# A change to a kernel

A Trainium2 kernel in raw Bass. Each change is traced through the code before it is run; then its result is given, and at the end why.

## The kernel

This version passes the check below. Parts that the changes do not touch are left out, as marked.

~~~python
from contextlib import ExitStack
import numpy as np
import concourse.bass as bass
from concourse import mybir
F32 = mybir.dt.float32
F32R = mybir.dt.float32r
ALU = mybir.AluOpType
ACT = mybir.ActivationFunctionType
AX_X = mybir.AxisListType.X
B, C, HH, WW = 4, 192, 32, 32
N = HH * WW
P = 128
CH = C // 2
GROUP = C // 32
PD, QK = 48, 16
QKV = 2 * QK + PD
NKT = N // P
HB = N // 2
QB = N // 4
C6 = C // 6
HD = C // 8
EPS = 1e-5
PW = WW + 2
UW = WW + 18
SP2 = 64
SPN = SP2 + PD
MASKED = -1e30
FILLS = 8
FIRST = {
    "ident": (P, P), "gavg": (CH, CH), "center": (PD, CH), "mean48": (PD, 1), "ones": (P, CH),
    "e48": (PD + 1, 1), "ln_w": (PD, 1), "ln_b": (PD, 1), "wqkvT": (PD, QKV),
    "bn1": (QKV, 4), "wproj": (CH, 2 * C), "bn2": (CH, 8),
}
SECOND = {
# ... lines 35 to 37 left out
    "w_ci1": (P, P), "b_ci1": (P, 1), "w_ci2a": (CH, 3 * C6), "b_ci2a": (P, 1),
    "ci2cT": (P, C6), "w_ci2b": (P, 14), "ci2cT_rep": (C6, P), "b_ci2b": (C6, 1), "b_ci2c": (P, 1),
    "wcoT": (P, C), "half_biases": (CH, 4), "w_spi": (CH, 2 * SPN), "b_spi": (SPN, 1),
    "w_spdw": (SPN, 9), "b_spdw": (SPN, 1), "w_spo": (SPN, C), "w_pr": (CH, 2 * C), "b_pr": (CH, 2),
}
def place(blocks, start):
    at = {}
    for name, (parts, cols) in blocks.items():
        at[name] = (parts, start, cols)
        start += cols
    return at, start
AT1, N1 = place(FIRST, 0)
AT2, NW = place(SECOND, N1)
AT = {**AT1, **AT2}
class Signal:
    def __init__(self, sem, per, before=0):
        self.sem, self.per, self.before = sem, per, before
    def at(self, b, k):
        return b * self.per + (k + self.before)
def build(nc, x, params, out):
    with ExitStack() as ctx:
        def sb(name, shape, dt=F32):
            return ctx.enter_context(nc.sbuf_tensor(name, shape, dt))
        def psum(name, shape):
            return ctx.enter_context(nc.psum_tensor(name, shape, F32))
        def sem(name):
            return ctx.enter_context(nc.semaphore(name))
        def sig(name, per, before=0):
            return Signal(sem(name), per, before)
        psA = psum("psA", [P, N])
        psB = psum("psB", [P, N])
        psO = psum("psO", [P, HB])
        R = [psum(f"psR{i}", [P, HB]) for i in range(3)]
        wt = sb("wt", [P, NW])
        def par(name):
            parts, off, cols = AT[name]
            return wt[0:parts, off:off + cols]
        def par2(name):
            return par(name).rearrange("p (h c) -> p h c", h=2)
        ident, ones = par("ident"), par("ones")
# ... lines 78 to 80 left out
        isd1 = sb("isd1", [QKV, 1])
        inv1 = sb("inv1", [QKV, 1])
        sh1 = sb("sh1", [QKV, 1])
        wl = sb("wl", [QKV, PD + 1])
        q3w = sb("q3w", [PD + 1, CH])
        k3w = sb("k3w", [PD + 1, CH])
        v1w = sb("v1w", [PD + 1, PD + 1])
        var2 = sb("var2", [CH, 2])
        isd2 = sb("isd2", [CH, 2])
        inv2 = sb("inv2", [CH, 2])
# ... lines 91 to 98 left out
        xt = sb("xt", [CH, 2, N])
# ... lines 100 to 104 left out
        gvar = [sb(f"gvar_{i}", [CH, 2]) for i in range(2)]
        gr = [sb(f"gr_{i}", [CH, 2]) for i in range(2)]
        gb = [sb(f"gb_{i}", [CH, 2]) for i in range(2)]
        xa = sb("xa", [PD, N])
        sq = sb("sq", [PD, N])
        pv8 = sb("pv8", [P, NKT])
        rT = sb("rT", [P, NKT])
        dg = sb("dg", [P, NKT, P])
        rb = sb("rb", [PD, N])
        xn = sb("xn", [64, N])
        qs = sb("qs", [P, N], F32R)
        ks = sb("ks", [P, N], F32R)
        vt = sb("vt", [P, NKT, PD + 1])
        nm = sb("nm", [P, NKT])
        nmr = sb("nmr", [P, NKT, 2], F32R)
        pT = [sb(f"pT{i}", [P, N]) for i in range(2)]
        osb = sb("osb", [PD + 1, N])
        xm = sb("xm", [CH, 2, N])
        x2 = sb("x2", [CH, 2, N])
        X = sb("X", [CH + 1, 2, N])
# ... lines 125 to 157 left out
        spp = sb("spp", [SPN, PW, PW])
        dd = sb("dd", [SPN, N])
        gl = sb("gl", [SPN, N])
        gmul = gl
        th = sb("th", [CH, 2, N])
        uu = sb("uu", [CH, 2, N])
        zz = uu
        oo = sb("oo", [CH, 2, N])
        s_w1, s_w2 = sem("params1_loaded"), sem("params2_loaded")
        s_fill, s_rows = sem("constants_filled"), sem("rows_of_ones")
        s_isd = sem("setup_rsqrt")
        s_ln = sem("lnmat_ready")
        s_su_pe = sem("setup_products")
        s_su = sem("setup_vector_steps")
        x_in = sig("x_in", 16)
        gst = [sig(f"channel_stats_{i}", 7) for i in range(2)]
        gav = [sig(f"group_means_{i}", 1) for i in range(2)]
        gmm = [sig(f"group_steps_{i}", 4) for i in range(2)]
        grr = [sig(f"group_rstd_{i}", 1) for i in range(2)]
        xa_s = sig("attended_normed", 1)
        xm_s = sig("relu_normed", 2)
        xc_s = sig("centered", 1)
        sq_s = sig("squares", 1)
# ... lines 181 to 185 left out
        rb_s = sig("rstd_rows_copied", 1)
        xn_s = sig("layer_normed", 1)
# ... lines 188 to 190 left out
        vt_s = sig("vT_copied", 1)
# ... lines 192 to 195 left out
        st_s = sig("scores_t", NKT)
        ex_s = sig("exps", NKT)
        pvd_s = sig("pv_done", NKT)
        oc_s = sig("attn_out_copied", 2)
        dn_s = sig("denominators", 1)
        dr_s = sig("denominators_inverted", 1)
        db_s = sig("denominator_rows", 1)
        xo_s = sig("attn_relu", 1)
        y_s = sig("proj1", 2)
        x2_s = sig("block1_out", 2)
        X_s = sig("normed2", 2)
# ... lines 207 to 248 left out
        spe_s = sig("sp_in_padded", 2)
        df_s = sig("sp_first_tap", 1)
        dv_s = sig("sp_conv", 16)
        gl_s = sig("gelu", 1)
        gu_s = sig("gelu_times_x2", 1)
        spo_s = sig("sp_out_product", 4)
        th_s = sig("spatial_tanh", 4)
        ap_s = sig("attended_product", 4)
# ... lines 257 to 263 left out
        def row(name):
            _, off, cols = AT[name]
            return wt[CH:CH + 1, off:off + cols]
        def halves(ps):
            return [ps[:, 0:HB], ps[:, HB:N]]
# ... lines 269 to 272 left out
            def load_x(b):
                sp.dma_start(xt[:], x[b].rearrange("h c n -> c h n")).then_inc(x_in.sem, 16)
# ... lines 275 to 303 left out
        def _(pe):
            mm = nc.tensor.matmul
            def setup():
                pe.wait_ge(s_w1, 16)
                pe.wait_ge(s_ln, 2)
                mm(psA[0:QKV, 0:PD + 1], par("wqkvT"), lnmat[:], start=True, stop=True).then_inc(s_su_pe, 1)
                pe.wait_ge(s_su, 8)
                mm(psB[0:PD + 1, 0:QKV], wl[:], ident[0:QKV, 0:QKV], start=True, stop=True).then_inc(s_su_pe, 1)
                wp = par2("wproj")
                for k in range(2):
                    for h in range(2):
                        last = mm(psA[0:CH, k * C + h * CH:k * C + (h + 1) * CH], wp[:, h, k * CH:(k + 1) * CH],
                                  dinv2[:, h, :], start=True, stop=True)
                last.then_inc(s_su_pe, 1)
            def setup2():
                pe.wait_ge(s_w2, 16)
                wv, wd = par2("wv"), par2("wdw1T")
                for jh in range(2):
                    for h in range(2):
                        last = mm(R[0][0:CH, jh * C:(jh + 1) * C], wv[:, h, jh * CH:(jh + 1) * CH],
                                  wd[:, h, :], start=(h == 0), stop=(h == 1))
                last.then_inc(s_su_pe, 1)
                mm(R[1][:, 0:1], par("ci2cT_rep"), par("b_ci2b"), start=True, stop=True).then_inc(s_su_pe, 1)
            def group_means(i, b, ps):
                pe.wait_ge(gst[i].sem, gst[i].at(b, 7))
                mm(ps[0:CH, 0:16], par("gavg"), mv[i][:].rearrange("p s k -> p (s k)"),
                   start=True, stop=True).then_inc(gav[i].sem, 1)
            def center(b):
                pe.wait_ge(xa_s.sem, xa_s.at(b, 1))
                for n in range(2):
                    last = mm(psA[0:CH, n * HB:(n + 1) * HB], par("center"), xa[:, n * HB:(n + 1) * HB],
                              start=True, stop=True)
                last.then_inc(xc_s.sem, 1)
            def pixel_var(b):
                pe.wait_ge(sq_s.sem, sq_s.at(b, 1))
                for t in range(NKT):
                    last = mm(psB[:, t:t + 1], sq[:, t * P:(t + 1) * P], par("mean48"), start=True, stop=True)
                last.then_inc(var_s.sem, 1)
            def spread(b, k, done):
                pe.wait_ge(dg_s.sem, dg_s.at(b, k))
                for n in range(2):
                    last = mm(psB[0:PD, n * HB:(n + 1) * HB], ones[:, 0:PD], dg[:, n * 4:(n + 1) * 4, :],
                              start=True, stop=True)
                last.then_inc(done.sem, 1)
            def qk_product(b, k):
                pe.wait_ge(xn_s.sem, xn_s.at(b, 1))
                w, ps = ((q3w, psB), (k3w, psA))[k]
                for n in range(2):
                    last = mm(ps[0:CH, n * HB:(n + 1) * HB], w[:], xn[0:PD + 1, n * HB:(n + 1) * HB],
                              start=True, stop=True)
                last.then_inc(qkp_s.sem, 1)
            def v_product(b):
                for t in range(NKT):
                    last = mm(psO[:, t * 64:t * 64 + PD + 1], xn[0:PD + 1, t * P:(t + 1) * P], v1w[:],
                              start=True, stop=True)
                last.then_inc(qkp_s.sem, 1)
            def score_rows(b, t):
                if t == 0:
                    pe.wait_ge(qk_s.sem, qk_s.at(b, 2))
                    pe.wait_ge(ql_s.sem, ql_s.at(b, 2))
                if t >= 2:
                    pe.wait_ge(nm_s.sem, nm_s.at(b, t - 1))
                ps = (psA, psB)[t % 2]
                for n in range(2):
                    last = mm(ps[:, n * HB:(n + 1) * HB], qs[0:CH, t * P:(t + 1) * P],
                              ks[0:CH, n * HB:(n + 1) * HB], start=True, stop=True)
                last.then_inc(mx_s.sem, 1)
# ... lines 371 to 385 left out
            def pv(b, t):
                if t == 0:
                    pe.wait_ge(vt_s.sem, vt_s.at(b, 1))
                pe.wait_ge(ex_s.sem, ex_s.at(b, t + 1))
                for n in range(2):
                    last = mm(psO[64 * n:64 * n + PD + 1, :], vt[:, t, :], pT[t % 2][:, n * HB:(n + 1) * HB],
                              start=(t == 0), stop=(t == NKT - 1))
                last.then_inc(pvd_s.sem, 1)
            def denominators(b):
                pe.wait_ge(oc_s.sem, oc_s.at(b, 2))
                for t in range(NKT):
                    last = mm(psA[:, t:t + 1], osb[:, t * P:(t + 1) * P], par("e48"), start=True, stop=True)
                last.then_inc(dn_s.sem, 1)
            def proj1(b, h):
                pe.wait_ge(xo_s.sem, xo_s.at(b, 1))
                ps = (psA, psB)[h]
                for n in range(2):
                    for k in range(2):
                        last = mm(ps[0:CH, n * HB:(n + 1) * HB], wp2[:, k, h * CH:(h + 1) * CH],
                                  xm[:, k, n * HB:(n + 1) * HB], start=(k == 0), stop=(k == 1))
                last.then_inc(y_s.sem, 1)
# ... lines 407 to 495 left out
            def ci1_product(c):
                pe.wait_ge(t4_s.sem, t4_s.at(c, 1))
                mm(R[0][:, 0:1], par("w_ci1"), tsum[:], start=True, stop=True).then_inc(cip_s.sem, 1)
# ... lines 499 to 534 left out
                              start=(k == 0), stop=(k == 1))
                last.then_inc(spi_s.sem, 1)
            def sp_out(c, k):
                pe.wait_ge(gu_s.sem, gu_s.at(c, 1))
                n, h = divmod(k, 2)
                if k >= 2:
                    pe.wait_ge(th_s.sem, th_s.at(c, k - 1))
                mm(R[1 + h][0:CH, :], par("w_spo")[SP2:SPN, h * CH:(h + 1) * CH],
                   gmul[SP2:SPN, n * HB:(n + 1) * HB], start=True, stop=True).then_inc(spo_s.sem, 1)
            def attended(c, k):
                n, h = divmod(k, 2)
                if k == 0:
                    pe.wait_ge(mte_s.sem, mte_s.at(c, 1))
                    pe.wait_ge(gt_s.sem, gt_s.at(c, 2))
                elif k < 3:
                    pe.wait_ge(th_s.sem, th_s.at(c, k + 2))
                else:
                    pe.wait_ge(uu_s.sem, uu_s.at(c, 1))
                ps = R[k % 3]
                mm(ps[0:CH, :], wmt[0:CH + 1, 0, h * CH:(h + 1) * CH], X[0:CH + 1, 0, n * HB:(n + 1) * HB],
                   start=True, stop=False)
                mm(ps[0:CH, :], wmt[0:CH, 1, h * CH:(h + 1) * CH], X[0:CH, 1, n * HB:(n + 1) * HB],
                   start=False, stop=False)
                mm(ps[0:CH, :], wco[:, h * CH:(h + 1) * CH], pr4[:, n * HB:(n + 1) * HB],
                   start=False, stop=True).then_inc(ap_s.sem, 1)
# ... lines 560 to 650 left out
            def both(c, b):
                block2(c)
                block1(b)
# ... lines 654 to 667 left out
        def _(dve):
            v = nc.vector
            def setup():
                v.memset(ks[CH:CH + 2, :].bitcast(F32), 1.0).then_inc(s_rows, 1)
                v.memset(X[CH:CH + 1, :, :], 1.0).then_inc(s_rows, 1)
                dve.wait_ge(s_rows, 2)
                dve.wait_ge(s_fill, 1)
                dve.wait_ge(s_w1, 16)
                v.tensor_scalar(lnmat[:, 0:PD], ident[0:PD, 0:PD], par("ln_w"), None, ALU.mult).then_inc(s_ln, 1)
                v.tensor_copy(lnmat[:, PD:PD + 1], par("ln_b")).then_inc(s_ln, 1)
                v.tensor_scalar(var1[:], bn1[:, 3:4], EPS, None, ALU.add).then_inc(s_su, 1)
                v.tensor_scalar(var2[:], bn2[:, 3, :], EPS, None, ALU.add).then_inc(s_su, 1)
                dve.wait_ge(s_isd, 2)
                v.tensor_tensor(inv1[:], bn1[:, 0:1], isd1[:], ALU.mult).then_inc(s_su, 1)
                v.tensor_tensor(inv2[:], bn2[:, 0, :], isd2[:], ALU.mult).then_inc(s_su, 1)
                dve.wait_ge(s_su, 4)
                dve.wait_ge(s_su_pe, 1)
                v.tensor_scalar(wl[:], psA[0:QKV, 0:PD + 1], inv1[:, 0:1], None, ALU.mult).then_inc(s_su, 1)
                for h in range(2):
                    v.tensor_scalar(dinv2[:, h, :], ident[0:CH, 0:CH], inv2[:, h:h + 1], None, ALU.mult)
                v.tensor_tensor(bias2[:], bn2[:, 2, :], inv2[:], ALU.mult)
                v.scalar_tensor_tensor(sh1[:], bn1[:, 2:3], inv1[:, 0:1], bn1[:, 1:2], ALU.mult, ALU.subtract).then_inc(s_su, 1)
                dve.wait_ge(s_su, 6)
                v.tensor_tensor(bias2[:], bn2[:, 1, :], bias2[:], ALU.subtract).then_inc(s_su, 1)
                v.tensor_tensor(wl[:, PD:PD + 1], wl[:, PD:PD + 1], sh1[:], ALU.subtract).then_inc(s_su, 1)
                v.memset(q3w[:], 0.0)
                v.memset(k3w[:], 0.0)
                v.tensor_copy(v1w[:, PD:PD + 1], par("e48")).then_inc(s_ln, 1)
                dve.wait_ge(s_ln, 3)
                dve.wait_ge(s_su_pe, 2)
                for j in range(3):
                    v.tensor_scalar(q3w[:, 32 * j:32 * j + QK], psB[0:PD + 1, 0:QK], QK ** -0.5, None, ALU.mult)
                    v.tensor_copy(k3w[:, 32 * j:32 * j + QK], psB[0:PD + 1, QK:2 * QK])
                v.tensor_copy(v1w[:, 0:PD], psB[0:PD + 1, 2 * QK:QKV])
                dve.wait_ge(s_su_pe, 3)
                v.tensor_copy(wp2[:], psA[0:CH, 0:2 * C].rearrange("p (k c) -> p k c", k=2)).then_inc(s_su, 1)
            def setup2():
                dve.wait_ge(s_w2, 16)
                dve.wait_ge(s_su_pe, 5)
                v.tensor_copy(wc1[0:CH, :, :], R[0][0:CH, 0:2 * C].rearrange("p (h c) -> p h c", h=2)).then_inc(s_su, 1)
                v.tensor_tensor(bci2[:], R[1][:, 0:1], par("b_ci2c"), ALU.add).then_inc(s_su, 1)
                v.tensor_tensor(wb[:], par("ci2cT").unsqueeze(1).broadcast_to([P, 14, C6]),
                                par("w_ci2b").unsqueeze(2).broadcast_to([P, 14, C6]), ALU.mult).then_inc(s_su, 1)
                v.tensor_scalar(hbias[:], par("half_biases"), 0.5, None, ALU.mult).then_inc(s_su, 1)
                v.tensor_scalar(wph[:], par2("w_pr"), 0.5, None, ALU.mult).then_inc(s_su, 1)
                v.tensor_copy(wc1[CH:CH + 1, 0, :], row("row_dw1_b"))
                v.tensor_copy(wmt[CH:CH + 1, 0, :], row("row_cp_out_b"))
                v.tensor_copy(wmc[CH:CH + 1, 0, :], row("row_cp_in_b")).then_inc(s_su, 1)
# ... lines 716 to 741 left out
            def diagonals(b, k, src):
                v.tensor_tensor(dg[:], ident.unsqueeze(1).broadcast_to([P, NKT, P]),
                                src[:].unsqueeze(2).broadcast_to([P, NKT, P]), ALU.mult).then_inc(dg_s.sem, 1)
            def pixel_var(b):
                dve.wait_ge(var_s.sem, var_s.at(b, 1))
                v.tensor_scalar(pv8[:], psB[:, 0:NKT], EPS, None, ALU.add).then_inc(pv_s.sem, 1)
            def rstd_diagonals(b):
                dve.wait_ge(rT_s.sem, rT_s.at(b, 1))
                diagonals(b, 1, rT)
            def layer_norm(b):
                dve.wait_ge(rb_s.sem, rb_s.at(b, 1))
                v.tensor_tensor(xn[0:PD, :], psA[0:PD, :], rb[:], ALU.mult).then_inc(xn_s.sem, 1)
            def q_low(b):
                dve.wait_ge(qk_s.sem, qk_s.at(b, 1))
                v.tensor_tensor(qs[32:64, :], psB[32:64, :], qs[32:64, :].bitcast(F32), ALU.subtract).then_inc(ql_s.sem, 1)
            def k_low(b):
                dve.wait_ge(qk_s.sem, qk_s.at(b, 2))
                v.tensor_tensor(ks[64:96, :], psA[64:96, :], ks[64:96, :].bitcast(F32), ALU.subtract).then_inc(ql_s.sem, 1)
            def v_copy(b):
                dve.wait_ge(qkp_s.sem, qkp_s.at(b, 3))
                v.tensor_copy(vt[:], psO[:].rearrange("p (t c) -> p t c", c=64)[:, :, 0:PD + 1]).then_inc(vt_s.sem, 1)
            def row_max(b, t):
                dve.wait_ge(mx_s.sem, mx_s.at(b, t + 1))
                v.tensor_reduce(nm[:, t:t + 1], (psA, psB)[t % 2][:], AX_X, ALU.max, negate=True).then_inc(nm_s.sem, 1)
            def split_max(b):
                dve.wait_ge(nm_s.sem, nm_s.at(b, NKT))
                v.tensor_copy(nmr[:, :, 0], nm[:]).then_inc(nm_s.sem, 1)
                dve.wait_ge(nm_s.sem, nm_s.at(b, NKT + 1))
                v.tensor_tensor(nmr[:, :, 1], nm[:], nmr[:, :, 0].bitcast(F32), ALU.subtract).then_inc(nm_s.sem, 1)
            def attn_out(b):
                dve.wait_ge(pvd_s.sem, pvd_s.at(b, NKT))
                v.tensor_copy(osb[:, HB:N], psO[64:64 + PD + 1, :]).then_inc(oc_s.sem, 1)
            def denominator_diagonals(b):
                dve.wait_ge(dn_s.sem, dn_s.at(b, 1))
                v.reciprocal(rT[:], psA[:, 0:NKT]).then_inc(dr_s.sem, 1)
                dve.wait_ge(dr_s.sem, dr_s.at(b, 1))
                diagonals(b, 2, rT)
            def attn_relu(b):
                dve.wait_ge(db_s.sem, db_s.at(b, 1))
                dve.wait_ge(xm_s.sem, xm_s.at(b, 2))
                v.scalar_tensor_tensor(xm[0:PD, 0, :], osb[0:PD, :], 0.0, psB[0:PD, :], ALU.max, ALU.mult).then_inc(xo_s.sem, 1)
            def block1_out(b, h):
                dve.wait_ge(y_s.sem, y_s.at(b, h + 1))
                v.scalar_tensor_tensor(x2[:, h, :], (psA, psB)[h][0:CH, :], bias2[:, h:h + 1], xt[:, h, :],
                                       ALU.add, ALU.add).then_inc(x2_s.sem, 1)
# ... lines 787 to 791 left out
            def gram_copy(c):
                dve.wait_ge(gp_s.sem, gp_s.at(c, 1))
                v.tensor_copy(gram[:], R[0][0:CH, 0:2 * C].rearrange("p (h c) -> p h c", h=2)).then_inc(ge_s.sem, 1)
            def times_w(c):
                dve.wait_ge(tue_s.sem, tue_s.at(c, 2))
                v.tensor_tensor(prd[:], tu[:], par2("wqkT"), ALU.mult).then_inc(prd_s.sem, 1)
            def clamp_norms(c):
                dve.wait_ge(kn_s.sem, kn_s.at(c, 1))
                v.tensor_scalar(nrm[:], R[0][0:CH, 0:4], 1e-24, None, ALU.max).then_inc(nrm_s.sem, 1)
# ... lines 801 to 825 left out
            def copy_wma(c):
                dve.wait_ge(mp_s.sem, mp_s.at(c, 1))
                v.tensor_copy(wma[:], R[1][0:CH, 0:2 * C].rearrange("p (h c) -> p h c", h=2)).then_inc(mae_s.sem, 1)
            def copy_wmc(c):
                dve.wait_ge(mp_s.sem, mp_s.at(c, 3))
                v.tensor_copy(wmc[0:CH, :, :], R[2][0:CH, 0:2 * C6].rearrange("p (h c) -> p h c", h=2)).then_inc(mce_s.sem, 1)
# ... lines 832 to 848 left out
            def gate_one(c):
                dve.wait_ge(gt_s.sem, gt_s.at(c, 2))
                v.tensor_scalar(gate2[:], gate[:], 1.0, None, ALU.add).then_inc(g2_s.sem, 1)
# ... lines 852 to 861 left out
            def sp_conv(c, k):
                tap, p = k // 2 + 1, k % 2
                dy, dx = divmod(tap, 3)
                if tap > 1:
                    dve.wait_ge(dv_s.sem, dv_s.at(c, k - 1))
                else:
                    dve.wait_ge(df_s.sem, df_s.at(c, 1))
                acc = dd[:, p * HB:(p + 1) * HB].rearrange("p (y x) -> p y x", x=WW)
                v.scalar_tensor_tensor(acc, spp[:, 16 * p + dy:16 * p + dy + 16, dx:dx + WW],
                                       par("w_spdw")[:, tap:tap + 1], acc, ALU.mult, ALU.add).then_inc(dv_s.sem, 1)
            def gelu_product(c):
                dve.wait_ge(gl_s.sem, gl_s.at(c, 1))
                v.tensor_tensor(gmul[SP2:SPN, :], gl[SP2:SPN, :], dd[SP2:SPN, :], ALU.mult).then_inc(gu_s.sem, 1)
            def gate_attended(c, k):
                n, h = divmod(k, 2)
                dve.wait_ge(ap_s.sem, ap_s.at(c, k + 1))
                dve.wait_ge(th_s.sem, th_s.at(c, k + 1))
                v.scalar_tensor_tensor(uu[:, h, n * HB:(n + 1) * HB], th[:, h, n * HB:(n + 1) * HB], 1.0,
                                       R[k % 3][0:CH, :], ALU.add, ALU.mult).then_inc(uu_s.sem, 1)
# ... lines 881 to 894 left out
            def block1(b):
# ... lines 896 to 910 left out
                row_max(b, 6)
                row_max(b, 7)
                split_max(b)
                attn_out(b)
                denominator_diagonals(b)
                attn_relu(b)
                block1_out(b, 0)
                block1_out(b, 1)
            def block2(c):
# ... lines 920 to 964 left out
                sp_conv(c, 13)
                sp_conv(c, 14)
                sp_conv(c, 15)
                gelu_product(c)
                gate_attended(c, 0)
                gate_attended(c, 1)
                gate_attended(c, 2)
# ... lines 972 to 996 left out
        def _(act):
            a = nc.scalar.activation
            ID = ACT.Identity
            def normed1(b):
                act.wait_ge(gmm[0].sem, gmm[0].at(b, 4))
                a(xa[:], xt[0:PD, 0, :], ID, bias=gb[0][0:PD, 0:1], scale=gr[0][0:PD, 0:1]).then_inc(xa_s.sem, 1)
            def squares(b):
                act.wait_ge(xc_s.sem, xc_s.at(b, 1))
                a(sq[:], psA[0:PD, :], ACT.Square).then_inc(sq_s.sem, 1)
            def relu_normed(b, h):
                a(xm[:, h, :], xt[:, h, :], ACT.Relu, bias=gb[0][:, h:h + 1],
                  scale=gr[0][:, h:h + 1]).then_inc(xm_s.sem, 1)
            def rstd_rows(b):
                act.wait_ge(rbp_s.sem, rbp_s.at(b, 1))
                a(rb[:], psB[0:PD, :], ACT.Copy).then_inc(rb_s.sem, 1)
            def q_high(b):
                act.wait_ge(qkp_s.sem, qkp_s.at(b, 1))
                a(qs[0:CH, :], psB[0:CH, :], ACT.Copy).then_inc(qk_s.sem, 1)
            def k_high(b):
                act.wait_ge(qkp_s.sem, qkp_s.at(b, 2))
                a(ks[0:CH, :], psA[0:CH, :], ACT.Copy).then_inc(qk_s.sem, 1)
            def max_copy(b):
                act.wait_ge(tm_s.sem, tm_s.at(b, 1))
                a(qs[CH:CH + 2, :], psB[0:2, :], ACT.Copy).then_inc(qm_s.sem, 1)
            def exps(b, t):
                act.wait_ge(st_s.sem, st_s.at(b, t + 1))
                if t >= 2:
                    act.wait_ge(pvd_s.sem, pvd_s.at(b, t - 1))
                a(pT[t % 2][:], (psA, psB)[t % 2][:], ACT.Exp).then_inc(ex_s.sem, 1)
            def attn_out(b):
                act.wait_ge(pvd_s.sem, pvd_s.at(b, NKT))
                a(osb[:, 0:HB], psO[0:PD + 1, :], ACT.Copy).then_inc(oc_s.sem, 1)
            def residual(c, h):
                a(xr[:, h, :], x2[:, h, :], ID, bias=par("b_pr")[:, h:h + 1]).then_inc(xr_s.sem, 1)
            def pad_conv1(c, k):
                h, n = divmod(k, 2)
                act.wait_ge(c1_s.sem, c1_s.at(c, k + 1))
                a(cp[:, h, 1 + 16 * n:17 + 16 * n, 1:1 + WW],
                  R[(1, 2, 0, 1)[k]][0:CH, :].rearrange("p (y x) -> p y x", x=WW), ACT.Copy).then_inc(ce_s.sem, 1)
            def conv2_first(c, h):
                act.wait_ge(ce_s.sem, ce_s.at(c, 2 * h + 2))
# ... lines 1038 to 1077 left out
            def pad_sp(c, n):
                act.wait_ge(spi_s.sem, spi_s.at(c, n + 1))
                a(spp[:, 1 + 16 * n:17 + 16 * n, 1:1 + WW],
                  R[1 + n][0:SPN, :].rearrange("p (y x) -> p y x", x=WW), ID,
                  bias=par("b_spi")).then_inc(spe_s.sem, 1)
            def sp_first(c):
                act.wait_ge(spe_s.sem, spe_s.at(c, 2))
                a(dd[:].rearrange("p (y x) -> p y x", x=WW), spp[:, 0:HH, 0:WW], ID, bias=par("b_spdw"),
                  scale=par("w_spdw")[:, 0:1]).then_inc(df_s.sem, 1)
            def gelu(c):
                act.wait_ge(dv_s.sem, dv_s.at(c, 16))
                a(gl[SP2:SPN, :], dd[0:PD, :], ACT.Gelu).then_inc(gl_s.sem, 1)
            def spatial_tanh(c, k):
                n, h = divmod(k, 2)
                act.wait_ge(spo_s.sem, spo_s.at(c, k + 1))
                a(th[:, h, n * HB:(n + 1) * HB], R[1 + h][0:CH, :], ACT.Tanh, scale=0.5,
                  bias=hbias[:, h:h + 1]).then_inc(th_s.sem, 1)
            def block1(b):
                normed1(b)
# ... lines 1097 to 1112 left out
            def block2(c):
# ... lines 1114 to 1134 left out
                pad_sp(c, 0)
                pad_sp(c, 1)
                sp_first(c)
                gelu(c)
                spatial_tanh(c, 0)
                spatial_tanh(c, 1)
                spatial_tanh(c, 2)
# ... lines 1142 to 1202 left out
def constants():
    k = np.arange(CH)
    same_group = (k[:, None] // GROUP) == (k[None, :] // GROUP)
    same_head = (k[:, None] // HD) == (k[None, :] // HD)
    e48 = np.zeros((PD + 1, 1), np.float32)
    e48[PD] = 1.0
    return {
        "ident": np.eye(P), "gavg": same_group / (4 * GROUP), "center": np.pad(np.eye(PD) - 1.0 / PD, ((0, 0), (0, CH - PD))),
        "mean48": np.full((PD, 1), 1.0 / PD), "ones": np.ones((P, CH)), "e48": e48,
        "mask": np.where(same_head, 0.0, MASKED),
    }
def pack(p):
    f = {k: np.asarray(v) for k, v in p.items()}
    l0 = {k[8:]: v for k, v in f.items() if k.startswith("L0_conv_")}
    l1 = {k[8:]: v for k, v in f.items() if k.startswith("L1_conv_")}
    def halves(m):
        return m.reshape(2, CH, -1).transpose(1, 0, 2).reshape(CH, -1)
    def split_sp(m):
        o = np.zeros(m.shape[:-1] + (SPN,), np.float32)
        o[..., 0:PD], o[..., SP2:SPN] = m[..., 0:PD], m[..., PD:2 * PD]
        return o
    w2a = l1["ci2a_w"][:, 0]
    w_ci2a = np.zeros((3, C6, 3, C6), np.float32)
    for ch in range(C6):
        w_ci2a[:, ch, :, ch] = w2a[ch].T
    w_ci2b = np.zeros((4, C6, 7, 2), np.float32)
    for dx in range(7):
        w_ci2b[dx % 4, :, :, dx // 4] = l1["ci2b_w"][:, 0, :, dx]
    w_spo = np.zeros((SPN, C), np.float32)
    w_spo[SP2:SPN] = l1["sp_out_w"][:, :, 0, 0].T
    ci2cT = l1["ci2c_w"][:, :, 0, 0].T
    blocks = {
        **constants(),
        "ln_w": l0["ln_w"][:, None], "ln_b": l0["ln_b"][:, None], "wqkvT": l0["w_qkv"].T,
        "bn1": np.stack([l0[f"bn1_{k}"] for k in "gbmv"], 1),
        "wproj": halves(l0["w_proj"]),
        "bn2": np.concatenate([halves(l0[f"bn2_{k}"][:, None]) for k in "gbmv"], 1),
        "wqkT": halves(l1["qkv_w"][0:2 * C].T), "wv": halves(l1["qkv_w"][2 * C:]),
        "wdw1T": halves(l1["dw1_w"][:, :, 0, 0].T), "wcpT": halves(l1["cp_in_w"][:, :, 0, 0].T),
        "wdw2": halves(l1["dw2_w"].reshape(C, 9)), "bdw2": halves(l1["dw2_b"][:, None]),
        "temp": halves(np.repeat(l1["temperature"].reshape(-1), HD)[:, None]),
        "w_ci1": np.tile(l1["ci1_w"][:, :, 0, 0].T, (4, 4)), "b_ci1": np.tile(l1["ci1_b"], 4)[:, None],
        "w_ci2a": w_ci2a.reshape(CH, 3 * C6), "b_ci2a": np.tile(l1["ci2a_b"], 4)[:, None],
        "ci2cT": np.tile(ci2cT, (4, 1)), "w_ci2b": w_ci2b.reshape(P, 14),
        "ci2cT_rep": np.tile(ci2cT, (1, 4)), "b_ci2b": l1["ci2b_b"][:, None],
        "b_ci2c": np.tile(l1["ci2c_b"], 4)[:, None], "wcoT": np.tile(l1["cp_out_w"][:, :, 0, 0].T, (4, 1)),
        "half_biases": np.concatenate([halves(l1["sp_out_b"][:, None]), halves(l1["cp_out_b"][:, None])], 1),
        "w_spi": split_sp(halves(l1["sp_in_w"][:, :, 0, 0].T).reshape(CH, 2, 2 * PD)).reshape(CH, -1),
        "b_spi": split_sp(l1["sp_in_b"])[:, None], "w_spdw": split_sp(l1["sp_dw_w"].reshape(2 * PD, 9).T).T,
        "b_spdw": split_sp(l1["sp_dw_b"])[:, None], "w_spo": w_spo,
        "w_pr": halves(l1["proj_w"].T), "b_pr": halves(l1["proj_b"][:, None]),
    }
    out = np.zeros((P, NW), np.float32)
    for name, (parts, off, cols) in AT.items():
        if name.startswith("row_"):
            out[CH, off:off + cols] = l1[name[4:]]
        else:
            out[0:parts, off:off + cols] = blocks[name]
    return out
def kernel(**inputs):
# ... lines 1263 to 1267 left out
    x_ap = nc.dram_tensor("x_dram", x.shape, F32, kind="ExternalInput").ap()
    p_ap = nc.dram_tensor("params_dram", params.shape, F32, kind="ExternalInput").ap()
    o_ap = nc.dram_tensor("out_dram", x.shape, F32, kind="ExternalOutput").ap()
# ... lines 1271 to 1274 left out
~~~

## The check

Each version is built for the chip and then run in the instruction-level simulator with its race detector on. The run must end, and the outputs must be finite and agree with the reference within bounds. A version can fail by a data race, a semaphore race, a deadlock, NaN or inf, wrong values, a read of memory that it has not written, or a refusal by the build. The simulator fills memory that was never written with NaN and refuses most reads of bytes that still belong to an earlier tile. The race detector takes semaphore waits and drains, with what follows from them, as order. Queue order serves between TensorE's matmuls and transposes, except in the row-tile case below; on another engine it does not order a compute instruction's write after an earlier compute instruction's read, whatever the distance. It also counts as data races, when nothing orders them, two engines on one PSUM bank and 32-partition quadrant, reads included; two matmuls from different row tiles of one tiling mode into one bank and quadrant; and two Pool instructions in which different Q7 cores both read or both write the same 16 partitions, the cores being counted from each operand's start partition. A wait on an engine's compute instruction covers its earlier compute instructions. Most reads of SBUF or PSUM bytes last written under another tensor's name are refused, padding included.

## Change 1, to the kernel above

~~~diff
--- before.py
+++ after.py
@@ -27,8 +27,8 @@
 MASKED = -1e30
 FILLS = 8
 FIRST = {
-    "ident": (P, P), "gavg": (CH, CH), "center": (PD, CH), "mean48": (PD, 1), "ones": (P, CH),
-    "e48": (PD + 1, 1), "ln_w": (PD, 1), "ln_b": (PD, 1), "wqkvT": (PD, QKV),
+    "ident": (P, P), "gavg": (CH, CH), "center": (SPN, SPN), "mean48": (SPN, 2), "ones": (P, CH),
+    "pick_den": (SPN + 1, 2), "pick_one": (SPN + 1, 1), "ln_w": (PD, 1), "ln_b": (PD, 1), "wqkvT": (PD, QKV),
     "bn1": (QKV, 4), "wproj": (CH, 2 * C), "bn2": (CH, 8),
 }
 SECOND = {
@@ -38,7 +38,7 @@
     "w_ci1": (P, P), "b_ci1": (P, 1), "w_ci2a": (CH, 3 * C6), "b_ci2a": (P, 1),
     "ci2cT": (P, C6), "w_ci2b": (P, 14), "ci2cT_rep": (C6, P), "b_ci2b": (C6, 1), "b_ci2c": (P, 1),
     "wcoT": (P, C), "half_biases": (CH, 4), "w_spi": (CH, 2 * SPN), "b_spi": (SPN, 1),
-    "w_spdw": (SPN, 9), "b_spdw": (SPN, 1), "w_spo": (SPN, C), "w_pr": (CH, 2 * C), "b_pr": (CH, 2),
+    "w_spdw": (SPN, 9), "b_spdw": (SPN, 1), "w_spo": (SPN, 2 * C), "w_pr": (CH, 2 * C), "b_pr": (CH, 2),
 }
 def place(blocks, start):
     at = {}
@@ -81,10 +81,10 @@
         isd1 = sb("isd1", [QKV, 1])
         inv1 = sb("inv1", [QKV, 1])
         sh1 = sb("sh1", [QKV, 1])
-        wl = sb("wl", [QKV, PD + 1])
-        q3w = sb("q3w", [PD + 1, CH])
-        k3w = sb("k3w", [PD + 1, CH])
-        v1w = sb("v1w", [PD + 1, PD + 1])
+        wl = sb("wl", [QKV, 2, SPN + 1])
+        q3w = sb("q3w", [SPN + 1, 2, CH])
+        k3w = sb("k3w", [SPN + 1, 2, CH])
+        v1w = sb("v1w", [SPN + 1, 2, PD + 1])
         var2 = sb("var2", [CH, 2])
         isd2 = sb("isd2", [CH, 2])
         inv2 = sb("inv2", [CH, 2])
@@ -105,20 +105,20 @@
         gvar = [sb(f"gvar_{i}", [CH, 2]) for i in range(2)]
         gr = [sb(f"gr_{i}", [CH, 2]) for i in range(2)]
         gb = [sb(f"gb_{i}", [CH, 2]) for i in range(2)]
-        xa = sb("xa", [PD, N])
-        sq = sb("sq", [PD, N])
+        xa = sb("xa", [SPN, HB])
+        sq = sb("sq", [SPN, HB])
         pv8 = sb("pv8", [P, NKT])
         rT = sb("rT", [P, NKT])
         dg = sb("dg", [P, NKT, P])
-        rb = sb("rb", [PD, N])
-        xn = sb("xn", [64, N])
+        rb = sb("rb", [SPN, HB])
+        xn = sb("xn", [SPN + 1, HB])
         qs = sb("qs", [P, N], F32R)
         ks = sb("ks", [P, N], F32R)
-        vt = sb("vt", [P, NKT, PD + 1])
+        vt = sb("vt", [P, NKT, SP2])
         nm = sb("nm", [P, NKT])
         nmr = sb("nmr", [P, NKT, 2], F32R)
         pT = [sb(f"pT{i}", [P, N]) for i in range(2)]
-        osb = sb("osb", [PD + 1, N])
+        osb = sb("osb", [P, HB])
         xm = sb("xm", [CH, 2, N])
         x2 = sb("x2", [CH, 2, N])
         X = sb("X", [CH + 1, 2, N])
@@ -158,7 +158,7 @@
         spp = sb("spp", [SPN, PW, PW])
         dd = sb("dd", [SPN, N])
         gl = sb("gl", [SPN, N])
-        gmul = gl
+        gmul = sb("gmul", [SPN, HB])
         th = sb("th", [CH, 2, N])
         uu = sb("uu", [CH, 2, N])
         zz = uu
@@ -174,7 +174,7 @@
         gav = [sig(f"group_means_{i}", 1) for i in range(2)]
         gmm = [sig(f"group_steps_{i}", 4) for i in range(2)]
         grr = [sig(f"group_rstd_{i}", 1) for i in range(2)]
-        xa_s = sig("attended_normed", 1)
+        xa_s = sig("attended_normed", 2)
         xm_s = sig("relu_normed", 2)
         xc_s = sig("centered", 1)
         sq_s = sig("squares", 1)
@@ -196,11 +196,11 @@
         st_s = sig("scores_t", NKT)
         ex_s = sig("exps", NKT)
         pvd_s = sig("pv_done", NKT)
-        oc_s = sig("attn_out_copied", 2)
+        oc_s = sig("attn_out_copied", 1)
         dn_s = sig("denominators", 1)
         dr_s = sig("denominators_inverted", 1)
         db_s = sig("denominator_rows", 1)
-        xo_s = sig("attn_relu", 1)
+        xo_s = sig("attn_relu", 2)
         y_s = sig("proj1", 2)
         x2_s = sig("block1_out", 2)
         X_s = sig("normed2", 2)
@@ -249,8 +249,8 @@
         spe_s = sig("sp_in_padded", 2)
         df_s = sig("sp_first_tap", 1)
         dv_s = sig("sp_conv", 16)
-        gl_s = sig("gelu", 1)
-        gu_s = sig("gelu_times_x2", 1)
+        gl_s = sig("gelu", 2)
+        gu_s = sig("gelu_times_x2", 2)
         spo_s = sig("sp_out_product", 4)
         th_s = sig("spatial_tanh", 4)
         ap_s = sig("attended_product", 4)
@@ -308,7 +308,10 @@
                 pe.wait_ge(s_ln, 2)
                 mm(psA[0:QKV, 0:PD + 1], par("wqkvT"), lnmat[:], start=True, stop=True).then_inc(s_su_pe, 1)
                 pe.wait_ge(s_su, 8)
-                mm(psB[0:PD + 1, 0:QKV], wl[:], ident[0:QKV, 0:QKV], start=True, stop=True).then_inc(s_su_pe, 1)
+                for n in range(2):
+                    last = mm(psB[0:SPN + 1, n * QKV:(n + 1) * QKV], wl[:, n, :], ident[0:QKV, 0:QKV],
+                              start=True, stop=True)
+                last.then_inc(s_su_pe, 1)
                 wp = par2("wproj")
                 for k in range(2):
                     for h in range(2):
@@ -329,33 +332,30 @@
                 mm(ps[0:CH, 0:16], par("gavg"), mv[i][:].rearrange("p s k -> p (s k)"),
                    start=True, stop=True).then_inc(gav[i].sem, 1)
             def center(b):
-                pe.wait_ge(xa_s.sem, xa_s.at(b, 1))
-                for n in range(2):
-                    last = mm(psA[0:CH, n * HB:(n + 1) * HB], par("center"), xa[:, n * HB:(n + 1) * HB],
-                              start=True, stop=True)
-                last.then_inc(xc_s.sem, 1)
+                pe.wait_ge(xa_s.sem, xa_s.at(b, 2))
+                mm(psA[0:SPN, 0:HB], par("center"), xa[:], start=True, stop=True).then_inc(xc_s.sem, 1)
             def pixel_var(b):
                 pe.wait_ge(sq_s.sem, sq_s.at(b, 1))
-                for t in range(NKT):
-                    last = mm(psB[:, t:t + 1], sq[:, t * P:(t + 1) * P], par("mean48"), start=True, stop=True)
+                for t in range(4):
+                    last = mm(psB[:, 2 * t:2 * t + 2], sq[:, t * P:(t + 1) * P], par("mean48"), start=True, stop=True)
                 last.then_inc(var_s.sem, 1)
             def spread(b, k, done):
                 pe.wait_ge(dg_s.sem, dg_s.at(b, k))
                 for n in range(2):
-                    last = mm(psB[0:PD, n * HB:(n + 1) * HB], ones[:, 0:PD], dg[:, n * 4:(n + 1) * 4, :],
+                    last = mm(psB[n * SP2:(n + 1) * SP2, 0:HB], ones[:, 0:SP2], dg[:, n:NKT:2, :],
                               start=True, stop=True)
                 last.then_inc(done.sem, 1)
             def qk_product(b, k):
                 pe.wait_ge(xn_s.sem, xn_s.at(b, 1))
                 w, ps = ((q3w, psB), (k3w, psA))[k]
                 for n in range(2):
-                    last = mm(ps[0:CH, n * HB:(n + 1) * HB], w[:], xn[0:PD + 1, n * HB:(n + 1) * HB],
-                              start=True, stop=True)
+                    last = mm(ps[0:CH, n * HB:(n + 1) * HB], w[:, n, :], xn[:], start=True, stop=True)
                 last.then_inc(qkp_s.sem, 1)
             def v_product(b):
-                for t in range(NKT):
-                    last = mm(psO[:, t * 64:t * 64 + PD + 1], xn[0:PD + 1, t * P:(t + 1) * P], v1w[:],
-                              start=True, stop=True)
+                w = 2 * (PD + 1)
+                for t in range(4):
+                    last = mm(psO[:, t * w:(t + 1) * w], xn[:, t * P:(t + 1) * P],
+                              v1w[:].rearrange("p n c -> p (n c)"), start=True, stop=True)
                 last.then_inc(qkp_s.sem, 1)
             def score_rows(b, t):
                 if t == 0:
@@ -388,16 +388,17 @@
                     pe.wait_ge(vt_s.sem, vt_s.at(b, 1))
                 pe.wait_ge(ex_s.sem, ex_s.at(b, t + 1))
                 for n in range(2):
-                    last = mm(psO[64 * n:64 * n + PD + 1, :], vt[:, t, :], pT[t % 2][:, n * HB:(n + 1) * HB],
+                    last = mm(psO[SP2 * n:SP2 * (n + 1), :], vt[:, t, :], pT[t % 2][:, n * HB:(n + 1) * HB],
                               start=(t == 0), stop=(t == NKT - 1))
                 last.then_inc(pvd_s.sem, 1)
             def denominators(b):
-                pe.wait_ge(oc_s.sem, oc_s.at(b, 2))
-                for t in range(NKT):
-                    last = mm(psA[:, t:t + 1], osb[:, t * P:(t + 1) * P], par("e48"), start=True, stop=True)
+                pe.wait_ge(oc_s.sem, oc_s.at(b, 1))
+                for t in range(4):
+                    last = mm(psA[:, 2 * t:2 * t + 2], osb[0:SPN + 1, t * P:(t + 1) * P], par("pick_den"),
+                              start=True, stop=True)
                 last.then_inc(dn_s.sem, 1)
             def proj1(b, h):
-                pe.wait_ge(xo_s.sem, xo_s.at(b, 1))
+                pe.wait_ge(xo_s.sem, xo_s.at(b, 2))
                 ps = (psA, psB)[h]
                 for n in range(2):
                     for k in range(2):
@@ -535,12 +536,12 @@
                               start=(k == 0), stop=(k == 1))
                 last.then_inc(spi_s.sem, 1)
             def sp_out(c, k):
-                pe.wait_ge(gu_s.sem, gu_s.at(c, 1))
                 n, h = divmod(k, 2)
+                pe.wait_ge(gu_s.sem, gu_s.at(c, n + 1))
                 if k >= 2:
                     pe.wait_ge(th_s.sem, th_s.at(c, k - 1))
-                mm(R[1 + h][0:CH, :], par("w_spo")[SP2:SPN, h * CH:(h + 1) * CH],
-                   gmul[SP2:SPN, n * HB:(n + 1) * HB], start=True, stop=True).then_inc(spo_s.sem, 1)
+                mm(R[1 + h][0:CH, :], par2("w_spo")[:, n, h * CH:(h + 1) * CH], gmul[:],
+                   start=True, stop=True).then_inc(spo_s.sem, 1)
             def attended(c, k):
                 n, h = divmod(k, 2)
                 if k == 0:
@@ -670,7 +671,11 @@
             def setup():
                 v.memset(ks[CH:CH + 2, :].bitcast(F32), 1.0).then_inc(s_rows, 1)
                 v.memset(X[CH:CH + 1, :, :], 1.0).then_inc(s_rows, 1)
-                dve.wait_ge(s_rows, 2)
+                v.memset(wl[:], 0.0).then_inc(s_rows, 1)
+                v.memset(xa[:], 0.0).then_inc(s_rows, 1)
+                v.memset(gmul[:], 0.0).then_inc(s_rows, 1)
+                v.memset(vt[:], 0.0).then_inc(s_rows, 1)
+                dve.wait_ge(s_rows, 6)
                 dve.wait_ge(s_fill, 1)
                 dve.wait_ge(s_w1, 16)
                 v.tensor_scalar(lnmat[:, 0:PD], ident[0:PD, 0:PD], par("ln_w"), None, ALU.mult).then_inc(s_ln, 1)
@@ -682,23 +687,29 @@
                 v.tensor_tensor(inv2[:], bn2[:, 0, :], isd2[:], ALU.mult).then_inc(s_su, 1)
                 dve.wait_ge(s_su, 4)
                 dve.wait_ge(s_su_pe, 1)
-                v.tensor_scalar(wl[:], psA[0:QKV, 0:PD + 1], inv1[:, 0:1], None, ALU.mult).then_inc(s_su, 1)
+                for n in range(2):
+                    v.tensor_scalar(wl[:, n, n * SP2:n * SP2 + PD], psA[0:QKV, 0:PD], inv1[:, 0:1], None, ALU.mult)
+                    last = v.tensor_scalar(wl[:, n, SPN:SPN + 1], psA[0:QKV, PD:PD + 1], inv1[:, 0:1], None, ALU.mult)
+                last.then_inc(s_su, 1)
                 for h in range(2):
                     v.tensor_scalar(dinv2[:, h, :], ident[0:CH, 0:CH], inv2[:, h:h + 1], None, ALU.mult)
                 v.tensor_tensor(bias2[:], bn2[:, 2, :], inv2[:], ALU.mult)
                 v.scalar_tensor_tensor(sh1[:], bn1[:, 2:3], inv1[:, 0:1], bn1[:, 1:2], ALU.mult, ALU.subtract).then_inc(s_su, 1)
                 dve.wait_ge(s_su, 6)
                 v.tensor_tensor(bias2[:], bn2[:, 1, :], bias2[:], ALU.subtract).then_inc(s_su, 1)
-                v.tensor_tensor(wl[:, PD:PD + 1], wl[:, PD:PD + 1], sh1[:], ALU.subtract).then_inc(s_su, 1)
+                v.tensor_tensor(wl[:, :, SPN:SPN + 1], wl[:, :, SPN:SPN + 1],
+                                sh1[:].unsqueeze(1).broadcast_to([QKV, 2, 1]), ALU.subtract).then_inc(s_su, 1)
                 v.memset(q3w[:], 0.0)
                 v.memset(k3w[:], 0.0)
-                v.tensor_copy(v1w[:, PD:PD + 1], par("e48")).then_inc(s_ln, 1)
+                v.tensor_copy(v1w[:, :, PD:PD + 1],
+                              par("pick_one").unsqueeze(1).broadcast_to([SPN + 1, 2, 1])).then_inc(s_ln, 1)
                 dve.wait_ge(s_ln, 3)
                 dve.wait_ge(s_su_pe, 2)
+                wt2 = psB[0:SPN + 1, 0:2 * QKV].rearrange("p (n c) -> p n c", n=2)
                 for j in range(3):
-                    v.tensor_scalar(q3w[:, 32 * j:32 * j + QK], psB[0:PD + 1, 0:QK], QK ** -0.5, None, ALU.mult)
-                    v.tensor_copy(k3w[:, 32 * j:32 * j + QK], psB[0:PD + 1, QK:2 * QK])
-                v.tensor_copy(v1w[:, 0:PD], psB[0:PD + 1, 2 * QK:QKV])
+                    v.tensor_scalar(q3w[:, :, 32 * j:32 * j + QK], wt2[:, :, 0:QK], QK ** -0.5, None, ALU.mult)
+                    v.tensor_copy(k3w[:, :, 32 * j:32 * j + QK], wt2[:, :, QK:2 * QK])
+                v.tensor_copy(v1w[:, :, 0:PD], wt2[:, :, 2 * QK:QKV])
                 dve.wait_ge(s_su_pe, 3)
                 v.tensor_copy(wp2[:], psA[0:CH, 0:2 * C].rearrange("p (k c) -> p k c", k=2)).then_inc(s_su, 1)
             def setup2():
@@ -750,7 +761,7 @@
                 diagonals(b, 1, rT)
             def layer_norm(b):
                 dve.wait_ge(rb_s.sem, rb_s.at(b, 1))
-                v.tensor_tensor(xn[0:PD, :], psA[0:PD, :], rb[:], ALU.mult).then_inc(xn_s.sem, 1)
+                v.tensor_tensor(xn[0:SPN, :], psA[0:SPN, 0:HB], rb[:], ALU.mult).then_inc(xn_s.sem, 1)
             def q_low(b):
                 dve.wait_ge(qk_s.sem, qk_s.at(b, 1))
                 v.tensor_tensor(qs[32:64, :], psB[32:64, :], qs[32:64, :].bitcast(F32), ALU.subtract).then_inc(ql_s.sem, 1)
@@ -759,7 +770,8 @@
                 v.tensor_tensor(ks[64:96, :], psA[64:96, :], ks[64:96, :].bitcast(F32), ALU.subtract).then_inc(ql_s.sem, 1)
             def v_copy(b):
                 dve.wait_ge(qkp_s.sem, qkp_s.at(b, 3))
-                v.tensor_copy(vt[:], psO[:].rearrange("p (t c) -> p t c", c=64)[:, :, 0:PD + 1]).then_inc(vt_s.sem, 1)
+                v.tensor_copy(vt[:, :, 0:PD + 1].rearrange("p (n t) c -> p t n c", n=2),
+                              psO[:, 0:NKT * (PD + 1)].rearrange("p (t n c) -> p t n c", t=4, n=2)).then_inc(vt_s.sem, 1)
             def row_max(b, t):
                 dve.wait_ge(mx_s.sem, mx_s.at(b, t + 1))
                 v.tensor_reduce(nm[:, t:t + 1], (psA, psB)[t % 2][:], AX_X, ALU.max, negate=True).then_inc(nm_s.sem, 1)
@@ -768,9 +780,6 @@
                 v.tensor_copy(nmr[:, :, 0], nm[:]).then_inc(nm_s.sem, 1)
                 dve.wait_ge(nm_s.sem, nm_s.at(b, NKT + 1))
                 v.tensor_tensor(nmr[:, :, 1], nm[:], nmr[:, :, 0].bitcast(F32), ALU.subtract).then_inc(nm_s.sem, 1)
-            def attn_out(b):
-                dve.wait_ge(pvd_s.sem, pvd_s.at(b, NKT))
-                v.tensor_copy(osb[:, HB:N], psO[64:64 + PD + 1, :]).then_inc(oc_s.sem, 1)
             def denominator_diagonals(b):
                 dve.wait_ge(dn_s.sem, dn_s.at(b, 1))
                 v.reciprocal(rT[:], psA[:, 0:NKT]).then_inc(dr_s.sem, 1)
@@ -779,7 +788,10 @@
             def attn_relu(b):
                 dve.wait_ge(db_s.sem, db_s.at(b, 1))
                 dve.wait_ge(xm_s.sem, xm_s.at(b, 2))
-                v.scalar_tensor_tensor(xm[0:PD, 0, :], osb[0:PD, :], 0.0, psB[0:PD, :], ALU.max, ALU.mult).then_inc(xo_s.sem, 1)
+                for n in range(2):
+                    p = slice(n * SP2, n * SP2 + PD)
+                    v.scalar_tensor_tensor(xm[0:PD, 0, n * HB:(n + 1) * HB], osb[p, :], 0.0, psB[p, 0:HB],
+                                           ALU.max, ALU.mult).then_inc(xo_s.sem, 1)
             def block1_out(b, h):
                 dve.wait_ge(y_s.sem, y_s.at(b, h + 1))
                 v.scalar_tensor_tensor(x2[:, h, :], (psA, psB)[h][0:CH, :], bias2[:, h:h + 1], xt[:, h, :],
@@ -869,9 +881,11 @@
                 acc = dd[:, p * HB:(p + 1) * HB].rearrange("p (y x) -> p y x", x=WW)
                 v.scalar_tensor_tensor(acc, spp[:, 16 * p + dy:16 * p + dy + 16, dx:dx + WW],
                                        par("w_spdw")[:, tap:tap + 1], acc, ALU.mult, ALU.add).then_inc(dv_s.sem, 1)
-            def gelu_product(c):
-                dve.wait_ge(gl_s.sem, gl_s.at(c, 1))
-                v.tensor_tensor(gmul[SP2:SPN, :], gl[SP2:SPN, :], dd[SP2:SPN, :], ALU.mult).then_inc(gu_s.sem, 1)
+            def gelu_product(c, n):
+                dve.wait_ge(gl_s.sem, gl_s.at(c, n + 1))
+                px = slice(n * HB, (n + 1) * HB)
+                v.tensor_tensor(gmul[n * SP2:n * SP2 + PD, :], gl[SP2:SPN, px], dd[SP2:SPN, px],
+                                ALU.mult).then_inc(gu_s.sem, 1)
             def gate_attended(c, k):
                 n, h = divmod(k, 2)
                 dve.wait_ge(ap_s.sem, ap_s.at(c, k + 1))
@@ -911,7 +925,6 @@
                 row_max(b, 6)
                 row_max(b, 7)
                 split_max(b)
-                attn_out(b)
                 denominator_diagonals(b)
                 attn_relu(b)
                 block1_out(b, 0)
@@ -965,7 +978,8 @@
                 sp_conv(c, 13)
                 sp_conv(c, 14)
                 sp_conv(c, 15)
-                gelu_product(c)
+                gelu_product(c, 0)
+                gelu_product(c, 1)
                 gate_attended(c, 0)
                 gate_attended(c, 1)
                 gate_attended(c, 2)
@@ -999,16 +1013,18 @@
             ID = ACT.Identity
             def normed1(b):
                 act.wait_ge(gmm[0].sem, gmm[0].at(b, 4))
-                a(xa[:], xt[0:PD, 0, :], ID, bias=gb[0][0:PD, 0:1], scale=gr[0][0:PD, 0:1]).then_inc(xa_s.sem, 1)
+                for n in range(2):
+                    a(xa[n * SP2:n * SP2 + PD, :], xt[0:PD, 0, n * HB:(n + 1) * HB], ID, bias=gb[0][0:PD, 0:1],
+                      scale=gr[0][0:PD, 0:1]).then_inc(xa_s.sem, 1)
             def squares(b):
                 act.wait_ge(xc_s.sem, xc_s.at(b, 1))
-                a(sq[:], psA[0:PD, :], ACT.Square).then_inc(sq_s.sem, 1)
+                a(sq[:], psA[0:SPN, 0:HB], ACT.Square).then_inc(sq_s.sem, 1)
             def relu_normed(b, h):
                 a(xm[:, h, :], xt[:, h, :], ACT.Relu, bias=gb[0][:, h:h + 1],
                   scale=gr[0][:, h:h + 1]).then_inc(xm_s.sem, 1)
             def rstd_rows(b):
                 act.wait_ge(rbp_s.sem, rbp_s.at(b, 1))
-                a(rb[:], psB[0:PD, :], ACT.Copy).then_inc(rb_s.sem, 1)
+                a(rb[:], psB[0:SPN, 0:HB], ACT.Copy).then_inc(rb_s.sem, 1)
             def q_high(b):
                 act.wait_ge(qkp_s.sem, qkp_s.at(b, 1))
                 a(qs[0:CH, :], psB[0:CH, :], ACT.Copy).then_inc(qk_s.sem, 1)
@@ -1025,7 +1041,7 @@
                 a(pT[t % 2][:], (psA, psB)[t % 2][:], ACT.Exp).then_inc(ex_s.sem, 1)
             def attn_out(b):
                 act.wait_ge(pvd_s.sem, pvd_s.at(b, NKT))
-                a(osb[:, 0:HB], psO[0:PD + 1, :], ACT.Copy).then_inc(oc_s.sem, 1)
+                a(osb[:], psO[:], ACT.Copy).then_inc(oc_s.sem, 1)
             def residual(c, h):
                 a(xr[:, h, :], x2[:, h, :], ID, bias=par("b_pr")[:, h:h + 1]).then_inc(xr_s.sem, 1)
             def pad_conv1(c, k):
@@ -1084,9 +1100,9 @@
                 act.wait_ge(spe_s.sem, spe_s.at(c, 2))
                 a(dd[:].rearrange("p (y x) -> p y x", x=WW), spp[:, 0:HH, 0:WW], ID, bias=par("b_spdw"),
                   scale=par("w_spdw")[:, 0:1]).then_inc(df_s.sem, 1)
-            def gelu(c):
-                act.wait_ge(dv_s.sem, dv_s.at(c, 16))
-                a(gl[SP2:SPN, :], dd[0:PD, :], ACT.Gelu).then_inc(gl_s.sem, 1)
+            def gelu(c, n):
+                act.wait_ge(dv_s.sem, dv_s.at(c, 15 + n))
+                a(gl[SP2:SPN, n * HB:(n + 1) * HB], dd[0:PD, n * HB:(n + 1) * HB], ACT.Gelu).then_inc(gl_s.sem, 1)
             def spatial_tanh(c, k):
                 n, h = divmod(k, 2)
                 act.wait_ge(spo_s.sem, spo_s.at(c, k + 1))
@@ -1135,7 +1151,8 @@
                 pad_sp(c, 0)
                 pad_sp(c, 1)
                 sp_first(c)
-                gelu(c)
+                gelu(c, 0)
+                gelu(c, 1)
                 spatial_tanh(c, 0)
                 spatial_tanh(c, 1)
                 spatial_tanh(c, 2)
@@ -1204,11 +1221,17 @@
     k = np.arange(CH)
     same_group = (k[:, None] // GROUP) == (k[None, :] // GROUP)
     same_head = (k[:, None] // HD) == (k[None, :] // HD)
-    e48 = np.zeros((PD + 1, 1), np.float32)
-    e48[PD] = 1.0
+    center, mean48 = np.zeros((SPN, SPN)), np.zeros((SPN, 2))
+    pick_den, pick_one = np.zeros((SPN + 1, 2)), np.zeros((SPN + 1, 1))
+    pick_one[SPN] = 1.0
+    for n in range(2):
+        rows = slice(n * SP2, n * SP2 + PD)
+        center[rows, rows] = np.eye(PD) - 1.0 / PD
+        mean48[rows, n] = 1.0 / PD
+        pick_den[n * SP2 + PD, n] = 1.0
     return {
-        "ident": np.eye(P), "gavg": same_group / (4 * GROUP), "center": np.pad(np.eye(PD) - 1.0 / PD, ((0, 0), (0, CH - PD))),
-        "mean48": np.full((PD, 1), 1.0 / PD), "ones": np.ones((P, CH)), "e48": e48,
+        "ident": np.eye(P), "gavg": same_group / (4 * GROUP), "center": center,
+        "mean48": mean48, "ones": np.ones((P, CH)), "pick_den": pick_den, "pick_one": pick_one,
         "mask": np.where(same_head, 0.0, MASKED),
     }
 def pack(p):
@@ -1228,8 +1251,9 @@
     w_ci2b = np.zeros((4, C6, 7, 2), np.float32)
     for dx in range(7):
         w_ci2b[dx % 4, :, :, dx // 4] = l1["ci2b_w"][:, 0, :, dx]
-    w_spo = np.zeros((SPN, C), np.float32)
-    w_spo[SP2:SPN] = l1["sp_out_w"][:, :, 0, 0].T
+    w_spo = np.zeros((SPN, 2, C), np.float32)
+    for n in range(2):
+        w_spo[n * SP2:n * SP2 + PD, n] = l1["sp_out_w"][:, :, 0, 0].T
     ci2cT = l1["ci2c_w"][:, :, 0, 0].T
     blocks = {
         **constants(),
@@ -1249,7 +1273,7 @@
         "half_biases": np.concatenate([halves(l1["sp_out_b"][:, None]), halves(l1["cp_out_b"][:, None])], 1),
         "w_spi": split_sp(halves(l1["sp_in_w"][:, :, 0, 0].T).reshape(CH, 2, 2 * PD)).reshape(CH, -1),
         "b_spi": split_sp(l1["sp_in_b"])[:, None], "w_spdw": split_sp(l1["sp_dw_w"].reshape(2 * PD, 9).T).T,
-        "b_spdw": split_sp(l1["sp_dw_b"])[:, None], "w_spo": w_spo,
+        "b_spdw": split_sp(l1["sp_dw_b"])[:, None], "w_spo": w_spo.reshape(SPN, 2 * C),
         "w_pr": halves(l1["proj_w"].T), "b_pr": halves(l1["proj_b"][:, None]),
     }
     out = np.zeros((P, NW), np.float32)
~~~

### Trace

1. Hunks in order.
   - Parameter tables: `center` becomes [112,112], `mean48` [112,2], `e48` splits into `pick_den` [113,2] and `pick_one` [113,1], and `w_spo` becomes [112,384].
   - Tiles: `wl`, `q3w`, `k3w`, `v1w` gain a half index. `xa`, `sq`, `rb`, `xn`, `osb` stack two pixel halves on partitions 0 and 64. `vt` is padded to 64 columns, and `gmul` becomes its own [112,512] tensor.
   - Signals per item: `xa_s` 2, `oc_s` 1, `xo_s` 2, `gl_s` 2, `gu_s` 2.
   - TensorE: setup transpose, `center`, `pixel_var`, `spread`, `qk_product`, `v_product`, `pv`, `denominators`, `proj1`, `sp_out`.
   - VectorE: four new memsets in setup, `wl`/`q3w`/`k3w`/`v1w` writes, `layer_norm`, `v_copy`, `attn_relu`, `gelu_product` split in two; `attn_out` removed.
   - ScalarE: `normed1`, `squares`, `rstd_rows`, `attn_out`, `gelu` split in two.
   - Host packing follows the new layouts.

2. Setup counts. `s_su` rises with var1, var2 (2), inv1, inv2 (4), the last `wl` write (5), sh1 (6), bias2 (7) and the shifted column (8). TensorE's `pe.wait_ge(s_su, 8)` still matches. `wl[:]` is zeroed before `dve.wait_ge(s_rows, 6)`, and there are six increments. The transposes write psB[0:113, 0:80] and [80:160], within one bank. `wt2` reads exactly those 160 columns, after `s_su_pe` 2. The `q3w`/`k3w` memsets precede the `s_ln` increment that is waited for at 3, so the later partial writes are ordered. `v1w` is fully covered by columns 0:48 and 48.

3. Is the half layout consistent? `xa` half n sits at partitions 64n..64n+47. `pixel_var` trip t=0 writes columns 0,1 and t=3 writes 6,7, so column 2t+n holds pixels n*512+t*128. `spread` uses `dg[:, n:NKT:2, :]`: columns 0,2,4,6 for n=0 and 1,3,5,7 for n=1, which is the right order. It writes rows 0..63 and 64..127 of one bank, and both matmuls contract over 128 rows, so no row tiles differ.

4. Padding rows of `center`: `v.memset(xa[:], 0.0)` supplies rows 48..63, and packed zeros give zero products. `rb` rows 0..111 all come from `spread`, so `xn` rows 0..111 are finite. The ordering of that memset against ScalarE's write of `xa` goes through `gmm[0]`, whose writers are left out; the printed lines do not contradict it.

5. Row 112 of `xn` must hold ones, because `wl[:, n, SPN]` carries the bias and `pick_one` selects row 112. `layer_norm` writes only rows 0..111. The writer of the ones row is in left-out lines that the diff does not alter; whether it fills the whole tensor or only old rows cannot be seen. This stays open.

6. Attention. `v_product` writes 4 x 98 = 392 columns of psO, inside one bank. `v_copy` maps (t,n) to key block n*4+t, the true pixel order. `vt` columns 49..63 were zeroed, so `pv` fills all 128 rows of psO and `attn_out` on ScalarE copies all of it. Denominators lie in rows 48 and 112, matching `pick_den`. The removed VectorE `attn_out` took a wait on `pvd_s` with it. `denominator_diagonals` waits on `dn_s`, which follows `oc_s.at(b,1)` on TensorE, which follows ScalarE's `pvd_s` wait, so that order survives.

7. `attn_relu` reads `osb[64:112]` and `psB[64:112, 0:HB]` for n=1 and writes `xm[0:48]`. One input is SBUF and one is PSUM, so the one-PSUM-input limit of the Trainium skill's PSUM page holds. `proj1` waits for both with `xo_s.at(b, 2)`.

8. `gelu` half 0 waits for `dv_s` 15. Trip k=14 is tap 8, p=0, so the first half of `dd` is finished; k=15 touches only columns 512..1023. Half 1 waits for 16. Both are correct.

9. Does `sp_out` read only what it waits for? The lines are `pe.wait_ge(gu_s.sem, gu_s.at(c, n + 1))` and `mm(..., par2("w_spo")[:, n, ...], gmul[:], ...)`. For c=0, k=0: n=0, h=0, the wait is `gu_s` >= 1. That is met when `gelu_product(c, 0)` has written `gmul[0:48, :]`. The matmul streams `gmul[:]`, all 112 partitions. Trip k=1 has n=0 too and the same wait.
   Meanwhile `gelu_product(c, 1)` writes `gmul[64:112, :]`, waiting only for `gl_s.at(c, 2)`, which ScalarE's `gelu(c, 1)` raises after `dv_s` 16. Neither refers to `spo_s`.

10. Could some other path order these two? For write before read, TensorE would need `gu_s` 2 or something VectorE issues after `gelu_product(c, 1)`. The next VectorE steps printed are `gate_attended`, which need `th_s`, hence `spo_s`, hence this very matmul. For read before write, VectorE would need a signal following `sp_out(c, 0)`: `th_s` comes from `spatial_tanh`, which ScalarE issues after both `gelu` calls, and VectorE waits for it only in `gate_attended`, after the product. Neither direction is ordered.

11. Does the zero half of the weights excuse it? `w_spo[64:112, 0]` is zero, so finite stale bytes would not change the value: first zeros from the memset, later the previous image's product. The bytes are nevertheless read by one engine while another writes them. The Trainium skill's architecture page calls unsynchronised concurrent access to the same memory a real hazard, and the check counts unordered accesses regardless of the weight. Trips k=2 and 3 wait for `gu_s` 2 and are safe.

12. Reuse across images: `gelu_product(c+1, 0)` follows `gate_attended` on VectorE, whose waits on `th_s` trace back to the earlier `sp_out` reads. A finite value result is therefore expected from this place.

13. Weighing. The unordered pair on `gmul[64:112, :]` (TensorE read at k=0 and 1 against VectorE's second-half write) exists for every image and on every schedule. The ones row of `xn` is merely unseen; were it unfilled, a read of unwritten memory would come earlier, but no printed line shows that. The forecast is a data race.

Verdict before the run: it fails with a data race (chance of passing: 5 in 100).

### Result

The version failed with a data race.

~~~text
RaceCondition: Single-core race (core 0)
READ(gmul) without proper synchronization with prior op WRITE(gmul) which is DVE instruction #147, but this READ is only synchronized with DVE instructions through #146.
Prior Instruction I-1265 : DVE TensorTensor wait:S[gelu]>=R[DVE_tmp_1106] out=[dt.float32@gmul_set+32768:[[512, 48], [1, 512]]] in=[dt.float32@gl_set+66048:[[1024, 48], [1, 512]], dt.float32@dd_set+66048:[[1024, 48], [1, 512]]] op=AluOpType.mult  update:S[gelu_times_x2]++1
Current Instruction I-503 :  PE Matmult wait:S[gelu_times_x2]>=R[PE_tmp_405] out=[dt.float32@psR1_set:[[512, 96], [1, 512]]] in=[dt.float32@gmul_set:[[512, 112], [1, 512]], dt.float32@wt_set+3882:[[4652, 112], [1, 96]]] start_tensor_calc=True stop_tensor_calc=True tile_size=(128, 128) tile_position=(0, 0)  update:S[sp_out_product]++1
~~~

## Trying a fix

Step 9 found this fault. I-1265 is `gelu_product(c, 1)`, writing 48 partitions from offset 32768 = 64 x 512, DVE #147; I-503 is `sp_out` with n = 0, reading all 112 while synchronized only through #146. The wait must count both products.

~~~diff
--- before.py
+++ after.py
@@ -538,5 +538,5 @@
             def sp_out(c, k):
                 n, h = divmod(k, 2)
-                pe.wait_ge(gu_s.sem, gu_s.at(c, n + 1))
+                pe.wait_ge(gu_s.sem, gu_s.at(c, 2))
                 if k >= 2:
                     pe.wait_ge(th_s.sem, th_s.at(c, k - 1))
~~~

Every `sp_out` now waits for both writes of `gmul`, so its 112-row read is ordered after them. `gelu_product(c, 1)` needs only `gl_s` 2, which follows `dv_s` 16 and no `spo_s`, so the wait adds no cycle. `gu_s` still rises by 2 per image. The main remaining risk is a second fault hidden so far, such as a reuse across images or the left-out fill of row 112 of `xn`. Chance of passing: 85 in 100.

The patched version passed the check.

The run confirms that waiting for both products removes the race, and that no second fault was hidden under this check; the patched version was not run on a chip. The patch cures the fault and gives up the overlap of `sp_out` trips 0 and 1 with the second product. "The wait must count both products" holds only for `gmul[:]`: slicing operand and weights to the half's 48 rows could keep `n + 1`, untested.

## Why change 1 failed

An operand is read over its whole extent, and an unordered read and write of the same bytes by two engines is a race whatever the weights hold. That rule is the check's and the message's. Before the change, one product wrote the whole `gmul[SP2:SPN, :]`, and its single increment covered all that `sp_out` read.

On a chip the numbers would likely survive (not run). `w_spo[n * SP2:n * SP2 + PD, n]` leaves the other half's weights zero, and the stale bytes are finite, memset zeros or an earlier product. The Trainium skill calls unsynchronised access a real hazard, but this code multiplies it by zero.

The trace in hindsight. The forecast was right. Steps 9 and 10 decided it and hold: the first set the wait beside the extent of the operand, the second found no other path that orders the pair. Steps 4 and 5 rested on left-out lines (the `gmm[0]` writers and the ones row of `xn`). The patched version changes only the `gu_s` wait and passed, so neither doubt was a fault under this check. Step 10's claim about where VectorE waits for `th_s` covers printed lines alone.

To carry over. When a producer is split into parts with a count per part, compare each consumer's wait with the whole extent of its operand: a matmul reads every partition it names, even those its zero weights cancel.
